# A change to a kernel

A Trainium2 kernel in Tile for eight cores. Each change is traced through the code before it is run; then its result is given, and at the end why.

## The inputs

From the reference program:

~~~python
kernel_name = 'mk_sandwich_d1_jaxref_r4_d23767'
_drawn_inputs = setup_float32
def setup_float32(seed: int=0):
    np.random.seed(seed)
    _w = jnp.asarray
    def _L0_attn_setup():
        import jax, jax.numpy as jnp
        import numpy as np
        def log_g(x):
            return jnp.where(x >= 0, jnp.log(jax.nn.relu(x) + 0.5), -jax.nn.softplus(-x))
        key = jax.random.key(0)
        k1, k2, k3 = jax.random.split(key, 3)
        B, S, D = (4, 1024, 512)
        D_INNER = int(D * 1.5)
        x = jax.random.normal(k1, (B, S, D), dtype=jnp.float32)
        w_hg = jax.random.normal(k2, (D, 2 * D_INNER), dtype=jnp.float32) * D ** (-0.5)
        w_out = jax.random.normal(k3, (D_INNER, D), dtype=jnp.float32) * D_INNER ** (-0.5)
        return {'x': x, 'w_hg': w_hg, 'w_out': w_out}
    _L0_attn_in = _L0_attn_setup()
    def _L0_ffn_setup():
        import jax, jax.numpy as jnp
        import numpy as np
        NUM_EXPERTS = 8
        TOP_K = 2
        EMB = 512
        MLP = 1024
        B, S = (4, 256)
        key = jax.random.key(0)
        ks = jax.random.split(key, 5)
        scale_x = 1.0
        return {'x': jax.random.normal(ks[0], (B, S, EMB), dtype=jnp.float32), 'gate_kernel': jax.random.normal(ks[1], (EMB, NUM_EXPERTS), dtype=jnp.float32) / np.sqrt(EMB), 'w0_kernel': jax.random.normal(ks[2], (NUM_EXPERTS, EMB, MLP), dtype=jnp.float32) / np.sqrt(EMB), 'w1_kernel': jax.random.normal(ks[3], (NUM_EXPERTS, EMB, MLP), dtype=jnp.float32) / np.sqrt(EMB), 'wo_kernel': jax.random.normal(ks[4], (NUM_EXPERTS, MLP, EMB), dtype=jnp.float32) / np.sqrt(MLP)}
    _L0_ffn_in = _L0_ffn_setup()
    _d = {'L0_attn_x': _L0_attn_in['x'], 'L0_attn_w_hg': _L0_attn_in['w_hg'], 'L0_attn_w_out': _L0_attn_in['w_out'], 'L0_ffn_gate_kernel': _L0_ffn_in['gate_kernel'], 'L0_ffn_w0_kernel': _L0_ffn_in['w0_kernel'], 'L0_ffn_w1_kernel': _L0_ffn_in['w1_kernel'], 'L0_ffn_wo_kernel': _L0_ffn_in['wo_kernel']}
    _x0 = _d['L0_attn_x']
    _d['L0_attn_x'] = jax.random.normal(jax.random.fold_in(jax.random.key(0), 1), (2, 1024, 512), dtype=_x0.dtype)
    del _x0
    return _d
def setup_float32(seed=0):
    import zlib
    import numpy as np
    out = dict(_drawn_inputs(seed))
    spreads = {}
    factors = {}
    for name, (base, spread) in spreads.items():
        noise = np.random.default_rng([zlib.crc32(name.encode()), seed]).standard_normal(out[name].shape)
        drawn = base * np.exp(spread * noise) if base else spread * noise
        out[name] = jnp.asarray(drawn.astype(out[name].dtype))
    for name, factor in factors.items():
        out[name] = (out[name] * factor).astype(out[name].dtype)
    return out
def setup_inputs():
    return {k: jnp.asarray(v).astype(jnp.bfloat16) for k, v in setup_float32(0).items()}
~~~

## The kernel

This version passes the check below.

~~~python
import numpy as np
from concourse import dve_ops, mybir
import concourse.bass as bass
from concourse.libnrt import PhysicalAddress, get_dma_mask_from_physical, logical_to_physical_core_id
BF = mybir.dt.bfloat16
F16 = mybir.dt.float16
F32 = mybir.dt.float32
I32 = mybir.dt.int32
U32 = mybir.dt.uint32
ALU = mybir.AluOpType
ACT = mybir.ActivationFunctionType
ET = mybir.EngineType
RG = [list(range(8))]
EPS = 1e-5
DEPTH = 4
NE = 4
W = 512
BIG = 3.38e38
LOADS = (9, 20)
YW = 384
def input_shard_spec():
    return {
        "L0_attn_x": ("core_a", ("core_b", "hbm"), None),
        "L0_ffn_w0_kernel": ("hbm", None, None),
        "L0_ffn_w1_kernel": ("hbm", None, None),
        "L0_ffn_wo_kernel": ("hbm", None, None),
    }
def kernel(tc, ins, outs):
    nc = tc.nc
    pe = nc.tensor
    x_in = ins["L0_attn_x"]
    whg_in = ins["L0_attn_w_hg"]
    wout_in = ins["L0_attn_w_out"]
    g_in = ins["L0_ffn_gate_kernel"]
    w0_in, w1_in, wo_in = ins["L0_ffn_w0_kernel"], ins["L0_ffn_w1_kernel"], ins["L0_ffn_wo_kernel"]
    out = outs[0]
    ctab = np.zeros((8, 20), np.float32)
    for c in range(8):
        for s in range(8):
            m = 1.0 if (s // 4 == c // 4 and s % 4 < c % 4) else 0.0
            ctab[c, s] = m
            ctab[c, 8 + s] = 1.0 - m
        ctab[c, 16:20] = NE * (c % 2) + np.arange(NE)
    ctab_t = nc.inline_tensor(ctab, name="ctab")
    sb_cm = tc.sbuf_pool(name="sb", bufs=1)
    sb = sb_cm.__enter__()
    at_cm = tc.sbuf_pool(name="at", bufs=1)
    ps_cm = tc.psum_pool(name="ps", bufs=1)
    ps = ps_cm.__enter__()
    at = at_cm.__enter__()
    chain = []
    def load(dst, src):
        d = nc.sync.dma_start(out=dst, in_=src)
        if len(chain) >= DEPTH:
            tc.add_manual_dep(d.ins, chain[-DEPTH].ins.name, mybir.DependencyInfo(mybir.DependencyClass.Sync, mybir.DependencyReason.DATA), reason="pace")
        chain.append(d)
    x_sb = sb.tile([128, 2, 512], BF, name="x_sb")
    nc.sync.dma_start(out=x_sb[:, 0], in_=x_in[0, 0:128])
    nc.scalar.dma_start(out=x_sb[:, 1], in_=x_in[0, 128:256])
    whg = at.tile([128, 4, 1536], BF, name="whg")
    whg_v = whg_in.rearrange("(k p) e -> p k e", p=128)
    for lo in (0, 384):
        nc.sync.dma_start(out=whg[:, :, lo:lo + 384], in_=whg_v[:, :, lo:lo + 384])
        nc.sync.dma_start(out=whg[:, :, 768 + lo:1152 + lo], in_=whg_v[:, :, 768 + lo:1152 + lo])
    wout = at.tile([128, 6, 512], BF, name="wout")
    nc.sync.dma_start(out=wout[:], in_=wout_in.rearrange("(k p) d -> p k d", p=128))
    gk = sb.tile([128, 4, 8], BF, name="gk")
    nc.sync.dma_start(out=gk[:], in_=g_in.rearrange("(k p) e -> p k e", p=128))
    pid = nc.sync.partition_id()
    cm = sb.tile([128, 20], F32, name="cm")
    nc.sync.dma_start(out=cm[:], in_=ctab_t[bass.ds(pid, 1), :].to_broadcast([128, 20]))
    wts, walls, pieces = [], [], []
    for e in range(NE):
        wall = sb.tile([128, 24, 512], BF, name=f"wall_{e}")
        walls.append(wall)
        w0 = wall[:, 0:8].rearrange("p (k a) m -> p k (a m)", a=2)
        w1 = wall[:, 8:16].rearrange("p (k a) m -> p k (a m)", a=2)
        wo = wall[:, 16:24]
        for dst, srcw in ((w0, w0_in[e]), (w1, w1_in[e]), (wo, wo_in[e])):
            n = dst.shape[1]
            sv = srcw.rearrange("(k p) m -> p k m", p=128)
            for q in range(4):
                pieces.append((dst[:, q * n // 4:(q + 1) * n // 4], sv[:, q * n // 4:(q + 1) * n // 4]))
        wts.append((w0, w1, wo))
    def load_weights(lo, hi, after=None):
        for i in range(lo, hi):
            load(*pieces[i])
            if after is not None:
                tc.add_manual_dep(chain[-1].ins, after.ins.name, mybir.DependencyInfo(mybir.DependencyClass.Sync, mybir.DependencyReason.DATA), reason="pace")
    load_weights(0, LOADS[0])
    hb = [ps.tile([128, 512], F32, name=f"hb{i}") for i in range(4)]
    yb = [ps.tile([128, 512], F32, name=f"yb{i}") for i in range(2)]
    G = ps.tile([128, 512], F32, name="G")
    CP = ps.tile([128, 512], F32, name="CP")
    H0 = CP[:].bitcast(F16)[:, 0:512].rearrange("p (a b) -> p a b", a=4)
    H = [H0, yb[1][:].bitcast(F16)[:, 0:512].rearrange("p (a b) -> p a b", a=4)]
    zb = sb.tile([128, 512], BF, name="zb")
    nc.vector.memset(zb[:], 0.0)
    def warm(n, rhs):
        for _ in range(n):
            pe.matmul(hb[3][:, 0:rhs.shape[1]], zb[:, 0:128], rhs, start=True, stop=True, skip_group_check=True)
    for z in (G, CP):
        pe.matmul(z[:], zb[:, 0:128], zb[:], start=True, stop=True, skip_group_check=True)
    warm(7, zb[:])
    tiny = sb.tile([128, 1], F32, name="tiny")
    nc.vector.memset(tiny[:], 0.0)
    epst = sb.tile([128, 1], F32, name="epst")
    nc.vector.memset(epst[:], EPS)
    nc.scalar.activation(tiny[:], tiny[:], ACT.Sqrt)
    ebase = sb.tile([128, 4], F32, name="ebase")
    nc.vector.memset(ebase[:], float(np.e))
    cx = sb.tile([128, 4, 5], F32, name="cx")
    c0 = sb.tile([128, 4, 5], F32, name="c0")
    nc.vector.memset(c0[:], 1.0)
    nc.vector.memset(c0[:, :, 0:1], 0.0)
    nc.vector.memset(cx[:], 0.0)
    mone = sb.tile([128, 4], F32, name="mone")
    nc.vector.memset(mone[:], -1.0)
    zeros = sb.tile([128, 256], F32, name="zeros")
    nc.vector.memset(zeros[:], 0.0)
    onesf = sb.tile([128, 9], F32, name="onesf")
    nc.vector.memset(onesf[:], 1.0)
    ones16 = sb.tile([128, 128], F16, name="ones16")
    nc.gpsimd.memset(ones16[:], 1.0)
    id16 = sb.tile([128, 128], F16, name="id16")
    nc.gpsimd.affine_select(out=id16[:], in_=ones16[:], pattern=[[-1, 128]], compare_op=ALU.is_equal, fill=0.0, base=0, channel_multiplier=1)
    ones = sb.tile([128, 128], BF, name="ones")
    nc.gpsimd.memset(ones[:], 1.0)
    tri = sb.tile([128, 128], BF, name="tri")
    nc.gpsimd.affine_select(out=tri[:], in_=ones[:], pattern=[[1, 128]], compare_op=ALU.is_gt, fill=0.0, base=0, channel_multiplier=-1)
    idb = sb.tile([128, 128], BF, name="idb")
    nc.gpsimd.affine_select(out=idb[:], in_=ones[:], pattern=[[-1, 128]], compare_op=ALU.is_equal, fill=0.0, base=0, channel_multiplier=1)
    def std(mv, nm):
        sd = sb.tile([128, 1], F32, name=f"sd_{nm}")
        nc.scalar.activation(sd[:], mv[:, 1:2], ACT.Sqrt, bias=epst[:])
        return sd
    def recip(sd, nm):
        rs = sb.tile([128, 1], F32, name=f"rs_{nm}")
        nc.vector.reciprocal(rs[:], sd[:])
        return rs
    def table(func, after):
        return nc.scalar.activation(tiny[:], after, func, scale=0.0, bias=epst[:])
    x1s = sb.tile([128, 2, 512], F32, name="x1s")
    x2n = sb.tile([128, 2, 512], F16, name="x2n")
    xpe = sb.tile([128, 2, 512], F16, name="xpe")
    ypo = sb.tile([128, 2, 512], BF, name="ypo")
    ype = sb.tile([128, 2, 512], BF, name="ype")
    xo = sb.tile([128, 2, 512], BF, name="xo")
    every = walls[0][:, 0:16].rearrange("p (r t) d -> p r t d", t=2)
    recv = sb.tile([48, 256], F16, name="recv")
    lgm = sb.tile([128, 2, 8], F32, name="lgm")
    lgo = sb.tile([128, 2, 8], F32, name="lgo")
    shift = sb.tile([128, 2], F32, name="shift")
    posm = sb.tile([128, 4, NE], F32, name="posm")
    w12 = sb.tile([128, 4, 2], F32, name="w12")
    slot = sb.tile([128, 4, 2], F32, name="slot")
    cnt_i = sb.tile([1, 16], I32, name="cnt_i")
    nc.vector.memset(cnt_i[:], 1)
    tch = sb.tile([128, 1], F32, name="tch")
    off_i = sb.tile([1, 24], I32, name="off_i")
    yp = [[sb.tile([128, 2, YW], BF, name=f"yp{h}{i}") for i in range(2)] for h in range(4)]
    mk = sb.tile([128, 4, NE], BF, name="mk")
    posf = sb.tile([128, 2], F32, name="posf")
    sA = sb.tile([128, 6, 9], F32, name="sA")
    sH = sb.tile([128, 6, 9], F32, name="sH")
    nc.vector.memset(sA[:], 0.0)
    nc.vector.memset(sH[:], 0.0)
    def to_pair(cc, dst, srcap, sem):
        for arm in tc.SwitchCoreId([ET.Pool], n=128):
            pa = PhysicalAddress.from_phys(arm.pa.phys ^ 1)
            cc.remote_dma(dst, srcap, remote_sem=sem, pid=pa.pnc, routing_id=pa.rid, dma_engine_mask=0xFFFF)
        cc.wait_inc(sem, 16, acquire=[dst])
    cc_cm = tc.collective(replica_groups=RG, shared_outs=[recv[:], xpe[:], lgo[:]], sems=3)
    cc = cc_cm.__enter__()
    xnT = at.tile([128, 4, 256], F16, name="xnT")
    xns = [sb.tile([128, 512], F16, name=f"xn{t}") for t in range(2)]
    sts = [sb.tile([128, 6], F32, name=f"st_x{t}") for t in range(2)]
    mvs = [sb.tile([128, 2], F32, name=f"mv_x{t}") for t in range(2)]
    def xnorm(t, rs):
        nc.vector.tensor_scalar(out=xns[t][:], in0=x_sb[:, t], scalar1=mvs[t][:, 0:1], scalar2=rs[:], op0=ALU.subtract, op1=ALU.mult)
        for k in range(4):
            pe.transpose(H[t][:, k], xns[t][:, k * 128:(k + 1) * 128], id16[:])
    with tc.manual_schedule(engines={ET.DVE}):
        nc.vector.bn_stats(sts[0][:], x_sb[:, 0])
        nc.vector.bn_aggr(mvs[0][:], sts[0][:])
        sd0 = std(mvs[0], "x0")
        nc.vector.bn_stats(sts[1][:], x_sb[:, 1])
        rx0 = recip(sd0, "x0")
        nc.vector.bn_aggr(mvs[1][:], sts[1][:])
        sd1 = std(mvs[1], "x1")
        xnorm(0, rx0)
        rx1 = recip(sd1, "x1")
        xnorm(1, rx1)
        for t in range(2):
            nc.vector.tensor_copy(xnT[:, :, t * 128:(t + 1) * 128], H[t])
    table(ACT.Sigmoid, sd1[:])
    hl = at.tile([128, 6, 256], F16, name="hl")
    Ac = at.tile([128, 6, 256], F16, name="Ac")
    with tc.sbuf_pool(name="sc", bufs=3) as sc:
        A_, S_, V_ = {}, {}, {}
        def scanA(j):
            nc.vector.tensor_tensor_scan(out=Ac[:, j], data0=A_[j][:], data1=zeros[:], initial=1.0, op0=ALU.mult, op1=ALU.add)
        def scanH(j):
            nc.vector.tensor_tensor_scan(out=hl[:, j], data0=A_[j][:], data1=V_[j][:], initial=0.0, op0=ALU.mult, op1=ALU.add)
        def gv(j):
            hg, sg, g = S_[j]
            if j in VEC:
                nc.vector.scalar_tensor_tensor(out=g[:], in0=hg[:, 0], scalar=0.5, in1=sg[:, 0], op0=ALU.add, op1=ALU.max)
            v = sc.tile([128, 256], F32, name="v")
            nc.gpsimd.tensor_tensor(out=v[:], in0=g[:], in1=sg[:, 1], op=ALU.mult)
            V_[j] = v
        VEC = (0, 4, 5)
        order = {0: ["A0", "g0"], 1: ["A1", "h0"], 2: ["A2", "h1"], 3: ["A3", "h2"], 4: ["g4", "A4"], 5: ["g5", "h3", "A5", "h4", "h5"]}
        with tc.manual_schedule(engines={ET.DVE}):
            for j in range(6):
                hg = hb[j % 4][:].rearrange("p (s c) -> p s c", s=2)
                for s in range(2):
                    for k in range(4):
                        pe.matmul(hg[:, s], whg[:, k, s * 768 + j * 128:s * 768 + (j + 1) * 128], xnT[:, k], start=(k == 0), stop=(k == 3), skip_group_check=True)
                a = sc.tile([128, 256], F32, name="a", bufs=6)
                nc.scalar.activation(a[:], hg[:, 1], ACT.Sigmoid, scale=-1.0)
                A_[j] = a
                sg = sc.tile([128, 2, 256], F32, name="sg")
                g = sc.tile([128, 256], F32, name="g")
                S_[j] = (hg, sg, g)
                if j not in VEC:
                    rl = sc.tile([128, 256], F32, name="rl")
                    ng = sc.tile([128, 256], F32, name="ng")
                    nc.scalar.activation(ng[:], hg[:, 0], ACT.Relu, scale=-1.0)
                    nc.scalar.activation(rl[:], hg[:, 0], ACT.Relu)
                    nc.scalar.activation(sg[:, 1], hg[:, 1], ACT.Sigmoid)
                    nc.scalar.activation(sg[:, 0], ng[:], ACT.Sigmoid, scale=-1.0)
                    nc.gpsimd.tensor_tensor(out=g[:], in0=rl[:], in1=sg[:, 0], op=ALU.add)
                    gv(j)
                else:
                    last_a = nc.scalar.activation(sg[:], hg, ACT.Sigmoid)
                for op in order[j]:
                    {"A": scanA, "h": scanH, "g": gv}[op[0]](int(op[1]))
    pe.transpose(H0[0:6, 0], Ac[:, :, 255], id16[:])
    pe.transpose(H0[0:6, 1], hl[:, :, 255], id16[:])
    endsT = sb.tile([6, 256], F16, name="endsT")
    ecp = nc.vector.tensor_copy(endsT[:], H0[0:6, 0:2].rearrange("p a b -> p (a b)"))
    warm(12, hl[:, 5])
    inc = cc.remote_dma_broadcast_einops(recv[:], endsT[:], remote_sem=cc.sems[0], repeat="R p f -> S (R p) f")
    cc.wait_inc(cc.sems[0], inc, acquire=[recv[:]])
    def later(ins_):
        tc.add_manual_dep(ins_.ins, ecp.ins.name, mybir.DependencyInfo(mybir.DependencyClass.Sync, mybir.DependencyReason.DATA), reason="idle time")
    iota1 = sb.tile([128, 512], F16, name="iota1")
    later(nc.gpsimd.iota(iota1[:], pattern=[[1, 512]], base=1, channel_multiplier=0, allow_small_or_imprecise_dtypes=True))
    sp = table(ACT.Sqrt, sd1[:])
    tc.add_manual_dep(sp.ins, last_a.ins.name, mybir.DependencyInfo(mybir.DependencyClass.Sync, mybir.DependencyReason.DATA), reason="table")
    for q in range(8):
        yz = nc.scalar.copy(yp[q // 2][q % 2][:].rearrange("p d s -> p (d s)").rearrange("p (a b) -> p a b", b=384), zb[:, 0:384].unsqueeze(1).to_broadcast([128, 2, 384]))
        tc.add_manual_dep(yz.ins, last_a.ins.name, mybir.DependencyInfo(mybir.DependencyClass.Sync, mybir.DependencyReason.DATA), reason="idle time")
    for t in range(2):
        for j in range(6):
            pe.matmul(yb[t][:], hl[:, j, t * 128:(t + 1) * 128], wout[:, j], start=(j == 0), stop=False, skip_group_check=True)
    for i in range(2):
        pe.transpose(H0[:, i, 0:48], recv[:, i * 128:(i + 1) * 128], id16[0:48, 0:48])
    for _ in range(4):
        pe.matmul(hb[3][:], recv[:, 0:128], zb[0:48, :], start=True, stop=True, skip_group_check=True)
    rv = [H0[:, i, 0:48].rearrange("p (r i) -> p i r", r=8) for i in range(2)]
    cm_m = cm[:, 0:8].unsqueeze(1).to_broadcast([128, 6, 8])
    cm_n = cm[:, 8:16].unsqueeze(1).to_broadcast([128, 6, 8])
    nc.vector.tensor_tensor(out=sA[:, :, 1:9], in0=rv[0], in1=cm_n, op=ALU.max)
    nc.vector.tensor_tensor(out=sH[:, :, 1:9], in0=rv[1], in1=cm_m, op=ALU.mult)
    hin = sb.tile([128, 6, 9], F32, name="hin")
    hs = nc.vector.tensor_tensor_scan(out=hin[:].rearrange("p a b -> p (a b)"), data0=sA[:].rearrange("p a b -> p (a b)"), data1=sH[:].rearrange("p a b -> p (a b)"), initial=0.0, op0=ALU.mult, op1=ALU.add)
    load_weights(LOADS[0], LOADS[1], hs)
    Ah = at.tile([128, 6, 256], F16, name="Ah")
    for j in range(6):
        if True:
            nc.vector.tensor_scalar(out=Ah[:, j], in0=Ac[:, j], scalar1=hin[:, j, 8:9], scalar2=None, op0=ALU.mult)
    for t in range(2):
        for j in range(6):
            pe.matmul(yb[t][:], Ah[:, j, t * 128:(t + 1) * 128], wout[:, j], start=False, stop=(j == 5), skip_group_check=True)
    warm(14, Ah[:, 5])
    x2T = at.tile([128, 2, 4, 128], F16, name="x2T")
    TB = [z[:].bitcast(F16)[:, 0:256].rearrange("p (a b) -> p a b", a=2) for z in (CP, G, hb[0], hb[1])]
    def tpose(t, h):
        for k in range(2):
            pe.transpose(TB[2 * t + h][:, k], x2n[:, t, (2 * h + k) * 128:(2 * h + k + 1) * 128], id16[:])
        (nc.scalar.copy if h == 0 else nc.vector.tensor_copy)(x2T[:, t, 2 * h:2 * h + 2], TB[2 * t + h])
    def logits(t):
        lp = (hb[2], yb[0])[t][:, 0:8]
        for k in range(4):
            pe.matmul(lp, x2T[:, t, k], gk[:, k], start=(k == 0), stop=(k == 3), skip_group_check=True)
        nc.scalar.copy(lgm[:, t], lp)
    def bn(t, srcap, nm):
        st = sb.tile([128, 6], F32, name=f"st_{nm}{t}")
        nc.vector.bn_stats(st[:], srcap)
        return st
    def ag(t, st, nm):
        mv = sb.tile([128, 2], F32, name=f"mv_{nm}{t}")
        nc.vector.bn_aggr(mv[:], st[:])
        return mv, std(mv, f"{nm}{t}")
    def resid(t, rs):
        nc.vector.scalar_tensor_tensor(out=x1s[:, t], in0=yb[t][:], scalar=rs[:], in1=x_sb[:, t], op0=ALU.mult, op1=ALU.add)
    def norm(t, mv2, rs2):
        nc.vector.tensor_scalar(out=x2n[:, t], in0=x1s[:, t], scalar1=mv2[:, 0:1], scalar2=rs2[:], op0=ALU.subtract, op1=ALU.mult)
    with tc.manual_schedule(engines={ET.DVE}):
        mo0, so0 = ag(0, bn(0, yb[0][:], "o"), "o")
        ro0 = recip(so0, "o0")
        bo1 = bn(1, yb[1][:], "o")
        resid(0, ro0)
        mo1, so1 = ag(1, bo1, "o")
        by0 = bn(0, x1s[:, 0], "y")
        ro1 = recip(so1, "o1")
        my0, sy0 = ag(0, by0, "y")
        resid(1, ro1)
        ry0 = recip(sy0, "y0")
        by1 = bn(1, x1s[:, 1], "y")
        my1, sy1 = ag(1, by1, "y")
        norm(0, my0, ry0)
        ry1 = recip(sy1, "y1")
        norm(1, my1, ry1)
        h0, h1 = (mo0, ro0), (mo1, ro1)
    to_pair(cc, xpe[:], x2n[:], cc.sems[1])
    nc.vector.tensor_copy(tch[:], iota1[:, 0:1])
    for t, hh in ((0, h0), (1, h1)):
        nc.gpsimd.tensor_tensor(out=shift[:, t:t + 1], in0=hh[0][:, 0:1], in1=hh[1][:], op=ALU.mult)
    with tc.manual_schedule(engines={ET.PE}):
        for t in range(2):
            for h in range(2):
                tpose(t, h)
        for t in range(2):
            logits(t)
    to_pair(cc, lgo[:], lgm[:], cc.sems[2])
    table(ACT.Silu, lgm[:, 1, 0:1])
    mx = sb.tile([128, 4, 8], F32, name="mx")
    ix = sb.tile([128, 4, 8], U32, name="ix")
    for t in range(4):
        lg = (lgm if t < 2 else lgo)[:, t % 2]
        mxi = nc.vector.max(mx[:, t], lg)
        nc.vector.max_index(ix[:, t], mx[:, t], lg)
    load_weights(LOADS[1], 12 * NE, mxi)
    dd = sb.tile([128, 4], F32, name="dd")
    nc.gpsimd.tensor_tensor(out=dd[:], in0=mx[:, :, 1], in1=mx[:, :, 0], op=ALU.subtract)
    nc.gpsimd.tensor_tensor(out=dd[:], in0=ebase[:], in1=dd[:], op=ALU.pow)
    den = sb.tile([128, 4], F32, name="den")
    nc.gpsimd.tensor_scalar(out=den[:], in0=dd[:], scalar1=1.0, scalar2=None, op0=ALU.add)
    nc.gpsimd.tensor_tensor(out=w12[:, :, 0], in0=den[:], in1=mone[:], op=ALU.pow)
    nc.gpsimd.tensor_tensor(out=w12[:, :, 1], in0=dd[:], in1=w12[:, :, 0], op=ALU.mult)
    mjj = sb.tile([128, 4, 2, NE], BF, name="mjj")
    nc.vector.tensor_tensor(out=mjj[:], in0=cm[:, 16:20].unsqueeze(1).unsqueeze(1).to_broadcast([128, 4, 2, NE]), in1=ix[:, :, 0:2].unsqueeze(3).to_broadcast([128, 4, 2, NE]), op=ALU.is_equal)
    nc.vector.tensor_tensor(out=mk[:], in0=mjj[:, :, 0], in1=mjj[:, :, 1], op=ALU.add)
    rr = G[:, 32:48].rearrange("p (t e) -> p t e", t=4)
    rp = G[:, 48:104].rearrange("p (t e) -> p t e", t=14)
    rf = G[:, 104:106]
    def count(o, w, i, start=False, stop=False):
        pe.matmul(o, w[:], i, start=start, stop=stop, skip_group_check=True)
    count(rr, tri, mk[:], start=True)
    count(rr[:, 1:4:2], ones, mk[:, 0:3:2], stop=True)
    count(rf, tri, mk[:, 2:4, 0], start=True)
    count(rf[:, 1:2], ones, mk[:, 2, 0:1])
    for i in range(2):
        count(rf, ones, mk[:, i, 0:1].to_broadcast([128, 2]), stop=(i == 1))
    for i in range(4):
        count(rp[:, 4], ones, mk[:, i], start=(i == 0), stop=(i == 3))
    for i in range(2):
        count(rp[:, 5:7], ones, mk[:, i:i + 3:2], start=(i == 0), stop=(i == 1))
    count(rp[:, 7:11], ones, mk[:], start=True, stop=True)
    for i in range(3):
        count(rp[:, 11 + i:14], ones, mk[:, i:i + 1].to_broadcast([128, 3 - i, NE]), start=(i == 0), stop=(i == 2))
    count(rp[:, 0:4], tri, mk[:], start=True, stop=True)
    nc.vector.tensor_scalar(out=cnt_i[:, 0:12].rearrange("p (k e) -> p k e", k=3), in0=rp[0:1, 4:7], scalar1=1.0, scalar2=None, op0=ALU.max)
    nc.vector.scalar_tensor_tensor(out=posm[:], in0=rr, scalar=1.0, in1=mk[:], op0=ALU.add, op1=ALU.mult)
    nc.vector.scalar_tensor_tensor(out=posf[:], in0=rf, scalar=1.0, in1=mk[:, 2:4, 0], op0=ALU.add, op1=ALU.mult)
    rsb = sb.tile([128, 14, NE], F32, name="rsb")
    xt = [x2n[:, 0], x2n[:, 1], xpe[:, 0], xpe[:, 1]]
    cc_cm.__exit__(None, None, None)
    at_cm.__exit__(None, None, None)
    ff_cm = tc.sbuf_pool(name="ff", bufs=2)
    ff = ff_cm.__enter__()
    srs = {}
    def counts(eng, cols, n, top, nm):
        regs = [eng.alloc_register(f"{nm}{i}") for i in range(n)]
        eng.load(regs, cnt_i[0:1, cols:cols + n])
        return [eng.snap(r, donate=True, min_val=1, max_val=top) for r in regs]
    def set_shapes(eng, first, cs):
        for i in range(0, len(cs), 4):
            rs_ = [eng.shape_register(first + i + q) for q in range(len(cs[i:i + 4]))]
            eng.move_shape(rs_, [[(1, c), (1, 1), (1, 1), (1, 1)] for c in cs[i:i + 4]])
            for q, sr in enumerate(rs_):
                srs[eng, first + i + q] = sr
    def shapes(eng, first, cols, n, top, nm):
        set_shapes(eng, first, counts(eng, cols, n, top, nm))
    def dyn(eng, i, ap):
        return ap.shape_from_register(srs[eng, i])
    pcs = counts(pe, 0, 12, W, "cntp")
    set_shapes(pe, 0, pcs[0:4])
    shapes(nc.scalar, 0, 0, 8, W, "cnta")
    aux = [yb[0], yb[1], G, CP]
    axn = [0]
    lb = hb
    lbn = [0]
    def onehot(e, t, P):
        o, i = P[t][:], iota1[:, 0:P[t].shape[1]]
        if e > 0:
            o, i = dyn(nc.vector, T(e, t // 2), o), dyn(nc.vector, T(e, t // 2), i)
        p = posf[:, t - 2:t - 1] if e == 0 and t > 1 else posm[:, t, e:e + 1]
        nc.vector.tensor_scalar(out=o, in0=i, scalar1=p, scalar2=None, op0=ALU.is_equal)
    def onehots():
        return [ff.tile([128, 256], BF, name=f"P{t}") for t in range(4)]
    def bank():
        axn[0] += 1
        return aux[axn[0] % 4]
    def gather(e, P, d):
        z = bank()
        for t in range(4):
            h = t // 2
            pe.matmul(dyn(pe, T(e, h), z[:, h * 256:(h + 1) * 256]), xt[t][:, d * 128:(d + 1) * 128], dyn(pe, T(e, h), P[t][:]), start=(t % 2 == 0), stop=(t % 2 == 1), skip_group_check=True)
        def evac():
            xg = xgs[e][d % 2]
            if d % 2 == 0:
                nc.scalar.activation(dyn(nc.scalar, T(e, 0), xg[:, d // 2, 0:256]), dyn(nc.scalar, T(e, 0), z[:, 0:256]), ACT.Copy)
                nc.scalar.copy(xg[:, d // 2, bass.ds(offa[st(2, e)], 256)], z[:, 256:512])
            else:
                nc.vector.tensor_copy(dyn(nc.vector, T(e, 0), xg[:, d // 2, 0:256]), dyn(nc.vector, T(e, 0), z[:, 0:256]))
                nc.vector.tensor_copy(xg[:, d // 2, bass.ds(offv[st(2, e)], 256)], z[:, 256:512])
        return evac
    def st(t, e):
        return 12 + 4 * (t - 1) + e
    def T(e, h=-1):
        return e + 4 * (h + 1)
    muls = []
    pend = []
    def flush():
        for f in pend:
            f()
        pend.clear()
    def L1(e, fill):
        w0, w1, _ = wts[e]
        hT = ff.tile([128, 8, W], BF, name="hT")
        for m in range(8):
            h = [lb[lbn[0] % 4], lb[(lbn[0] + 1) % 4]]
            lbn[0] += 2
            for s, wt in ((0, w0), (1, w1)):
                for k in range(4):
                    pe.matmul(dyn(pe, T(e), h[s][:]), wt[:, k, m * 128:(m + 1) * 128], dyn(pe, T(e), xgs[e][k % 2][:, k // 2]), start=(k == 0), stop=(k == 3), skip_group_check=True)
            sl_ = ff.tile([128, W], BF, name="sl", bufs=3)
            nc.scalar.activation(dyn(nc.scalar, T(e), sl_[:]), dyn(nc.scalar, T(e), h[0][:]), ACT.Silu)
            mul = nc.vector.custom_op(dve_ops.TENSOR_MUL_SAT, out=dyn(nc.vector, T(e), hT[:, m]), in0=dyn(nc.vector, T(e), sl_[:]), in1=dyn(nc.vector, T(e), h[1][:]), s0=BIG, s1=-BIG)
            muls.append(mul)
            flush()
            for f in fill.get(m, ()):
                r_ = f()
                if r_ is not None:
                    pend.append(r_)
        return hT
    def L2(e, hT, d):
        wo = wts[e][2]
        z = bank()
        for k in range(8):
            pe.matmul(dyn(pe, T(e), z[:]), wo[:, k, d * 128:(d + 1) * 128], dyn(pe, T(e), hT[:, k]), start=(k == 0), stop=(k == 7), skip_group_check=True)
        def evac(tiles=(2, 0, 3, 1)):
            cp, off = (nc.scalar.copy, offa) if d % 2 == 0 else (nc.vector.tensor_copy, offv)
            for t in tiles:
                o = slice(0, 128) if e == 0 else bass.ds(off[3 * t + e - 1], 128)
                i = slice(0, 128) if t == 0 else bass.ds(off[st(t, e)], 128)
                cp(yp[t][d % 2][:, d // 2, o], z[:, i])
        return evac
    P0 = [ff.tile([128, W], BF, name=f"Pf{t}", bufs=1) for t in range(4)]
    for t in range(4):
        onehot(0, t, P0)
    nc.vector.tensor_copy(rsb[:], rp)
    shapes(nc.vector, 0, 0, 12, W, "cntv")
    xgs = [[ff.tile([128, 2, W], BF, name=f"xg{i}", bufs=4) for i in range(2)] for _ in range(4)]
    g0 = [yb[0], yb[1], CP, hb[3]]
    for t in range(4):
        for d in range(4):
            pe.matmul(dyn(pe, T(0), g0[d][:]), xt[t][:, d * 128:(d + 1) * 128], dyn(pe, T(0), P0[t][:]), start=(t == 0), stop=(t == 3), skip_group_check=True)
    for d in range(4):
        nc.scalar.activation(dyn(nc.scalar, T(0), xgs[0][d % 2][:, d // 2]), dyn(nc.scalar, T(0), g0[d][:]), ACT.Copy)
    set_shapes(pe, 4, pcs[4:12])
    incl = sb.tile([128, 4, 5], F32, name="incl")
    def prep_offsets():
        nc.vector.tensor_copy(cx[:, :, 1:5], rsb[:, 7:11])
        nc.vector.tensor_tensor_scan(out=incl[:].rearrange("p a b -> p (a b)"), data0=c0[:].rearrange("p a b -> p (a b)"), data1=cx[:].rearrange("p a b -> p (a b)"), initial=0.0, op0=ALU.mult, op1=ALU.add)
        nc.vector.tensor_copy(off_i[:, 0:12].rearrange("p (a b) -> p a b", a=4), incl[0:1, :, 1:4])
        nc.vector.tensor_copy(off_i[:, 12:24].rearrange("p (a b) -> p a b", a=3), rsb[0:1, 11:14])
    def prep_slots():
        gs = sb.tile([128, 4, NE], F32, name="gs")
        nc.vector.scalar_tensor_tensor(out=gs[:], in0=rsb[:, 0:4], scalar=1.0, in1=incl[:, :, 0:4], op0=ALU.add, op1=ALU.add)
        gm = sb.tile([128, 4, 2, NE], F32, name="gm")
        nc.vector.tensor_tensor(out=gm[:], in0=gs[:].unsqueeze(2).to_broadcast([128, 4, 2, NE]), in1=mjj[:], op=ALU.mult)
        nc.vector.reduce_sum(slot[:].unsqueeze(3), gm[:], axis=mybir.AxisListType.X)
    def offsets(eng, cols, n, top, nm):
        rg = [eng.alloc_register(f"{nm}{e}") for e in range(n)]
        eng.load(rg, off_i[0:1, cols:cols + n])
        return [eng.snap(r, donate=True, min_val=0, max_val=top[i // 4]) for i, r in enumerate(rg)]
    offa, offv = [], []
    def prep_regs():
        offa.extend(offsets(nc.scalar, 0, 24, (256, 256, 256, 128, 256, 384), "offa"))
        offv.extend(offsets(nc.vector, 0, 24, (256, 256, 256, 128, 256, 384), "offv"))
    C = ff.tile([128, 4, 2, 128], F16, name="C", bufs=1)
    pas = {}
    def cmat(t):
        pa = ff.tile([128, 256], F16, name="pa", bufs=4)
        pb = ff.tile([128, 256], F16, name="pb", bufs=4)
        for j, q in enumerate((pa, pb)):
            nc.vector.tensor_scalar(out=q[:], in0=iota1[:, 0:256], scalar1=slot[:, t, j:j + 1], scalar2=w12[:, t, j:j + 1], op0=ALU.is_equal, op1=ALU.mult)
        nc.gpsimd.tensor_tensor(out=pa[:], in0=pa[:], in1=pb[:], op=ALU.add)
        pas[t] = pa
    order_t = (2, 0, 3, 1)
    def ctrans(i):
        z = bank()
        for q in range(4):
            pe.matmul(z[:, q * 128:(q + 1) * 128], pas[order_t[2 * i + q // 2]][:, (q % 2) * 128:(q % 2 + 1) * 128], idb[:], start=True, stop=True, skip_group_check=True)
        return lambda: nc.scalar.copy(C[:, 2 * i:2 * i + 2].rearrange("p t a b -> p (t a b)"), z[:])
    hts = []
    Ps = [P0, onehots(), None, None]
    prep_offsets()
    for t in range(4):
        onehot(1, t, Ps[1])
    ysl = walls[1][:, 0:8].rearrange("p (h s) d -> p h s d", h=4)
    acc = [z[:] for z in hb]
    def ytrans(t, sl, z):
        for d in range(4):
            pe.matmul(z[:, d * 128:(d + 1) * 128], yp[t][d % 2][:, d // 2, sl * 128:(sl + 1) * 128], idb[:], start=True, stop=True, skip_group_check=True)
        (nc.scalar.copy if sl % 2 == 0 else nc.vector.tensor_copy)(ysl[:, t, sl], z[:])
    def combine(t):
        for sl in range(2):
            pe.matmul(acc[t], C[:, order_t.index(t), sl], ysl[:, t, sl], start=(sl == 0), stop=False, skip_group_check=True)
    def idadd(t):
        pe.matmul(acc[t], idb[:], ype[:, t], start=False, stop=True, skip_group_check=True)
    groups = ((2,), (4, 6), (1, 3), (5, 7))
    ov = out.rearrange("b (q t p) d -> p (b q) t d", t=2, p=128)
    def finish():
        fs_, nbs, x2s = [], [], []
        def fnb(t):
            nb = sb.tile([128, 1], F32, name=f"nb{t}")
            nc.vector.scalar_tensor_tensor(out=nb[:], in0=fs_[t][0][:, 0:1], scalar=fs_[t][1][:], in1=shift[:, t:t + 1], op0=ALU.mult, op1=ALU.add)
            nbs.append(nb)
        def fx2(t):
            x2 = ff.tile([128, 512], F32, name="x2")
            nc.vector.scalar_tensor_tensor(out=x2[:], in0=acc[t], scalar=fs_[t][1][:], in1=x1s[:, t], op0=ALU.mult, op1=ALU.add)
            x2s.append(x2)
        def fxo(t):
            nc.vector.tensor_scalar(out=xo[:, t], in0=x2s[t][:], scalar1=nbs[t][:], scalar2=None, op0=ALU.subtract)
        for t in range(2):
            mf, sf = ag(t, bn(t, acc[t], "f"), "f")
            fs_.append((mf, recip(sf, f"f{t}")))
            fnb(t)
            fx2(t)
            fxo(t)
        for t in range(2):
            for arm in tc.SwitchCoreId([ET.Pool, ET.SP, ET.Activation], n=512):
                lgc = arm.logical
                r = lgc % 8
                par = arm.pa.node_id & 1
                phys = [logical_to_physical_core_id(lgc - r + q, par, trn_type="TRN2") for q in range(8)]
                bits = [bin(get_dma_mask_from_physical(phys[q], phys[0])).count("1") for q in range(1, 8)]
                if r:
                    pa_ = PhysicalAddress.from_phys(phys[0], node_id=arm.pa.node_id)
                    c2.remote_dma(every[:, r, t], xo[:, t], remote_sem=c2.sems[2 + 4 * t + [r in g for g in groups].index(True)], pid=pa_.pnc, routing_id=pa_.rid, dma_engine_mask=get_dma_mask_from_physical(arm.pa.phys, phys[0]))
                else:
                    nc.sync.dma_start(out=ov[:, 0, t], in_=xo[:, t])
                    for q, g in enumerate(groups):
                        part = slice(g[0], g[-1] + 1, 2)
                        c2.wait_inc(c2.sems[2 + 4 * t + q], sum(bits[r_ - 1] for r_ in g), acquire=[every[:, r_, t] for r_ in g])
                        (nc.sync if q < 2 else nc.scalar).dma_start(out=ov[:, part, t], in_=every[:, part, t])
    with tc.manual_schedule(engines={ET.PE, ET.DVE, ET.Activation}):
        for e in range(4):
            fill = {m: [] for m in range(8)}
            if e < 3:
                for d in range(4):
                    fill[d + (1 if e == 0 else 0)].append(lambda e=e, d=d: gather(e + 1, Ps[e + 1], d))
            if e > 0:
                for d in range(4):
                    fill[d // 2 if e == 3 else d + 4].append(lambda e=e, d=d: L2(e - 1, hts[e - 1], d))
            if e == 0:
                fill[0].append(prep_regs)
                fill[6].append(prep_slots)
            if e == 1:
                for t in range(4):
                    fill[t].append(lambda t=t: cmat(order_t[t]))
            if e < 2:
                Ps[e + 2] = onehots()
                for t in range(4):
                    fill[4 + t].append(lambda e=e, t=t: onehot(e + 2, t, Ps[e + 2]))
            if e == 2:
                c2_cm = tc.collective(replica_groups=RG, shared_outs=[ype[:], walls[0][:]], sems=10)
                c2 = c2_cm.__enter__()
                for i in range(2):
                    fill[2 + 3 * i].append(lambda i=i: ctrans(i))
            hts.append(L1(e, fill))
        flush()
        table(ACT.Sqrt, lgm[:, 1, 0:1])
        ev = [L2(3, hts[3], d) for d in range(4)]
        for f in ev:
            f()
        ytrans(2, 0, hb[0])
        ytrans(2, 1, hb[1])
        ytrans(0, 0, hb[3])
        ytrans(0, 1, bank())
        combine(2)
        nc.scalar.copy(ypo[:, 0], acc[2])
        ytrans(3, 0, bank())
        ytrans(3, 1, bank())
        combine(0)
        ytrans(1, 0, bank())
        ytrans(1, 1, bank())
        combine(3)
        nc.scalar.copy(ypo[:, 1], acc[3])
        to_pair(c2, ype[:, 0], ypo[:, 0], c2.sems[0])
        to_pair(c2, ype[:, 1], ypo[:, 1], c2.sems[1])
        idadd(0)
        combine(1)
        idadd(1)
        finish()
    c2_cm.__exit__(None, None, None)
    ff_cm.__exit__(None, None, None)
    ps_cm.__exit__(None, None, None)
    sb_cm.__exit__(None, None, None)
~~~

## The check

Each version is built for the chip and then run in the instruction-level simulator with its race detector on. The run must end, and the outputs must be finite and agree with the reference within bounds. A version can fail by a data race, a semaphore race, a deadlock, NaN or inf, wrong values, a read of memory that it has not written, or a refusal by the build. The simulator fills memory that was never written with NaN and refuses most reads of bytes that still belong to an earlier tile. Tile gives a tile its slot at its first write; tiles of one tag take their slots in the order in which the code first writes them, while other ready work may be reordered; a deadlock over slots is found when the kernel is built.

## Change 1, to the kernel above

~~~diff
--- before.py
+++ after.py
@@ -165,11 +165,12 @@
     sH = sb.tile([128, 6, 9], F32, name="sH")
     nc.vector.memset(sA[:], 0.0)
     nc.vector.memset(sH[:], 0.0)
-    def to_pair(cc, dst, srcap, sem):
+    def to_pair(cc, dst, srcap, sem, wait=True):
         for arm in tc.SwitchCoreId([ET.Pool], n=128):
             pa = PhysicalAddress.from_phys(arm.pa.phys ^ 1)
             cc.remote_dma(dst, srcap, remote_sem=sem, pid=pa.pnc, routing_id=pa.rid, dma_engine_mask=0xFFFF)
-        cc.wait_inc(sem, 16, acquire=[dst])
+        if wait:
+            cc.wait_inc(sem, 16, acquire=[dst])
     cc_cm = tc.collective(replica_groups=RG, shared_outs=[recv[:], xpe[:], lgo[:]], sems=3)
     cc = cc_cm.__enter__()
     xnT = at.tile([128, 4, 256], F16, name="xnT")
@@ -425,6 +426,7 @@
         return e + 4 * (h + 1)
     muls = []
     pend = []
+    late = []
     def flush():
         for f in pend:
             f()
@@ -508,6 +510,11 @@
         for q in range(4):
             pe.matmul(z[:, q * 128:(q + 1) * 128], pas[order_t[2 * i + q // 2]][:, (q % 2) * 128:(q % 2 + 1) * 128], idb[:], start=True, stop=True, skip_group_check=True)
         return lambda: nc.scalar.copy(C[:, 2 * i:2 * i + 2].rearrange("p t a b -> p (t a b)"), z[:])
+    def l2_fill(e, d):
+        f = L2(e - 1, hts[e - 1], d)
+        if e < 3 or d < 2:
+            return f
+        late.append(f)
     hts = []
     Ps = [P0, onehots(), None, None]
     prep_offsets()
@@ -538,13 +545,7 @@
             x2s.append(x2)
         def fxo(t):
             nc.vector.tensor_scalar(out=xo[:, t], in0=x2s[t][:], scalar1=nbs[t][:], scalar2=None, op0=ALU.subtract)
-        for t in range(2):
-            mf, sf = ag(t, bn(t, acc[t], "f"), "f")
-            fs_.append((mf, recip(sf, f"f{t}")))
-            fnb(t)
-            fx2(t)
-            fxo(t)
-        for t in range(2):
+        def send(t):
             for arm in tc.SwitchCoreId([ET.Pool, ET.SP, ET.Activation], n=512):
                 lgc = arm.logical
                 r = lgc % 8
@@ -560,6 +561,19 @@
                         part = slice(g[0], g[-1] + 1, 2)
                         c2.wait_inc(c2.sems[2 + 4 * t + q], sum(bits[r_ - 1] for r_ in g), acquire=[every[:, r_, t] for r_ in g])
                         (nc.sync if q < 2 else nc.scalar).dma_start(out=ov[:, part, t], in_=every[:, part, t])
+        for t in range(2):
+            mf = sb.tile([128, 2], F32, name=f"mv_f{t}")
+            nc.vector.bn_aggr(mf[:], bn(t, acc[t], "f")[:])
+            rs = sb.tile([128, 1], F32, name=f"rs_f{t}")
+            nc.gpsimd.tensor_scalar(out=rs[:], in0=mf[:, 1:2], scalar1=EPS, scalar2=-0.5, op0=ALU.add, op1=ALU.pow)
+            if t == 0:
+                c2.wait_inc(c2.sems[1], 16, acquire=[ype[:, 1]])
+                idadd(1)
+            fs_.append((mf, rs))
+            fnb(t)
+            fx2(t)
+            fxo(t)
+            send(t)
     with tc.manual_schedule(engines={ET.PE, ET.DVE, ET.Activation}):
         for e in range(4):
             fill = {m: [] for m in range(8)}
@@ -568,7 +582,7 @@
                     fill[d + (1 if e == 0 else 0)].append(lambda e=e, d=d: gather(e + 1, Ps[e + 1], d))
             if e > 0:
                 for d in range(4):
-                    fill[d // 2 if e == 3 else d + 4].append(lambda e=e, d=d: L2(e - 1, hts[e - 1], d))
+                    fill[d + (0 if e == 3 else 4)].append(lambda e=e, d=d: l2_fill(e, d))
             if e == 0:
                 fill[0].append(prep_regs)
                 fill[6].append(prep_slots)
@@ -586,10 +600,12 @@
                     fill[2 + 3 * i].append(lambda i=i: ctrans(i))
             hts.append(L1(e, fill))
         flush()
-        table(ACT.Sqrt, lgm[:, 1, 0:1])
+        for f in late:
+            f()
         ev = [L2(3, hts[3], d) for d in range(4)]
         for f in ev:
             f()
+        warm(2, zb[:])
         ytrans(2, 0, hb[0])
         ytrans(2, 1, hb[1])
         ytrans(0, 0, hb[3])
@@ -603,11 +619,11 @@
         ytrans(1, 1, bank())
         combine(3)
         nc.scalar.copy(ypo[:, 1], acc[3])
-        to_pair(c2, ype[:, 0], ypo[:, 0], c2.sems[0])
-        to_pair(c2, ype[:, 1], ypo[:, 1], c2.sems[1])
+        for t in range(2):
+            to_pair(c2, ype[:, t], ypo[:, t], c2.sems[t], False)
+        c2.wait_inc(c2.sems[0], 16, acquire=[ype[:, 0]])
         idadd(0)
         combine(1)
-        idadd(1)
         finish()
     c2_cm.__exit__(None, None, None)
     ff_cm.__exit__(None, None, None)
~~~

### Trace

1. The hunks, in order.
   - `to_pair` gains `wait=True`; its `wait_inc(sem, 16, acquire=[dst])` becomes conditional.
   - A list `late` is added.
   - `l2_fill(e, d)` wraps `L2(e - 1, ...)`; for e = 3 and d >= 2 the evacuation goes into `late`. This touches the `aux` banks and `yp`.
   - In `finish`, the switch body becomes `send(t)`, called inside the per-t loop. `ag`/`recip` give way to `bn_aggr` plus a GpSimd add/pow into `rs_f{t}`. `wait_inc(c2.sems[1])` and `idadd(1)` move between t = 0's statistics and `fnb(0)`.
   - The fill index for e = 3 changes from `d // 2` to `d`.
   - `table(ACT.Sqrt, ...)` goes and the `late` calls come in. `warm(2, zb[:])` is added before `ytrans`, writing `hb[3]`.
   - Both pair sends are issued first, then the wait on `sems[0]`.

2. Is a postponed bank overwritten before its evacuation? `aux` has four banks and `bank()` cycles through them. During e = 3 there is no gather (`if e < 3`) and no `ctrans` (`if e == 2`), so the only calls are `L2(2, d)` at m = 0, 1, 2, 3. Call these banks b0 to b3. The next four calls are `L2(3, d)`, which take b0 to b3 again. The evacuation of b0 is pended at m = 0 and flushed at m = 1; that of b1 is pended at m = 1 and flushed at m = 2. Those of b2 and b3 run in `for f in late: f()`, before the `L2(3, ...)` list is built. Each bank's read is therefore traced before its next write, and Tile orders the pair.

3. Can that form a cycle among the manually ordered engines? On PE, `L2(3, 2)` waits for the ScalarE copies of b2, and `L2(3, 3)` for the VectorE copies of b3. In their own queues those copies follow the Silu and multiply of L1(3), which need earlier PE matmuls. The late copies need L2(2) matmuls issued at m = 2 and 3. Every arrow points backward in program order.

4. Does the delay break the overwrite order in `yp`? Each evacuation writes a 128-wide window, and a later expert's window covers the tail left by an earlier one. For d = 2, expert 2 writes at `off[3*t+1]` and expert 3 at `off[3*t+2]`, both on ScalarE into `yp[t][0][:, 1]`. For d = 3 both are on VectorE into `yp[t][1][:, 1]`. `late` precedes `ev`, so expert 3 still writes last. The Trainium skill describes these two queues as strict FIFO, and Tile tracks the write pair as well. The values stay as before.

5. Does `l2_fill` return the right things? With e = 1 or 2 it returns f, which L1 appends to `pend`. With e = 3 and d = 2 it returns None, so `if r_ is not None` skips it. `hts[2]` was appended before L1(3) runs. `hT` has two buffers: L1(3) takes the slot of `hts[1]`, whose last readers, L2(1), were issued during e = 2. `hts[2]` keeps its slot until the `L2(2, 3)` matmuls. This place is clean.

6. `warm(2, zb[:])` writes `hb[3]`. Is live data there? L1(3) at m = 7 uses `hb[2]` and `hb[3]`, since lbn advances by 2 and 16 per expert is a multiple of 4. The multiply for m = 7 reads `hb[3]`, and `warm` carries a write-after-read dependency on it. L2(3) at k = 7 already needs that product, so nothing is delayed in a circle. The next writer is `ytrans(0, 0, hb[3])`, whose four column blocks start fresh. `zb` was cleared at the top and is never rewritten. The warm result is never read.

7. Who supplies `rs_f{t}`? The new line is `nc.gpsimd.tensor_scalar(out=rs[:], in0=mf[:, 1:2], scalar1=EPS, scalar2=-0.5, op0=ALU.add, op1=ALU.pow)`. Its input is an SBUF [128, 1] F32 written by `bn_aggr`, and its output is SBUF F32. No PSUM operand reaches GpSimd, the engine the skill bars from PSUM. Pow on this engine already appears as `tensor_tensor` with `ALU.pow`, and `tensor_scalar` appears for `den`; the combination with an immediate is the new form, and no printed rule excludes it. Variance plus 1e-5 is positive, so the power is finite and equals the former 1/sqrt. VectorE then reads `rs` in `fnb` and `fx2` through a tracked dependency.

8. Does removing the Sqrt table leave an activation without its set? The `std` calls for "f" went with it. What ScalarE still runs afterwards is `nc.scalar.copy`, and the skill says copy is filler in every set. The names `mv_f`, `rs_f` and `st_f` are each created once per t; `ag` and `recip` no longer create the first two.

9. Is every `ype` read still behind its wait? `to_pair(..., False)` runs for t = 0, 1; then `c2.wait_inc(c2.sems[0], 16, acquire=[ype[:, 0]])` precedes `idadd(0)`. In `finish` at t = 0, `c2.wait_inc(c2.sems[1], 16, acquire=[ype[:, 1]])` precedes `idadd(1)`. Each semaphore receives one transfer of 16 from the partner and has one wait of 16, so no other increment can satisfy it.

10. Could the partners block each other? Both sends stand before both waits in program order. They read only `ypo`, made from `acc[2]` and `acc[3]`, which is local work. Core c and c^1 each send both halves without needing a receipt, so both waits are met.

11. Accumulation groups: `acc[0]` = `hb[0]` gets combine(0), then `idadd(0)` with stop; `acc[1]` = `hb[1]` gets combine(1), then `idadd(1)`. `bn(0, acc[0])` reads `hb[0]` while `idadd(1)` may write `hb[1]`; the banks differ, so no collision arises. At t = 1, `bn(1, acc[1])` comes after `idadd(1)` in the trace and waits on it.

12. `send(0)` now precedes t = 1's arithmetic. `xo[:, 0]` is read by the transfer while `fxo(1)` writes `xo[:, 1]`; the byte ranges are disjoint. At core r = 0 the arms wait on `sems[2..5]` for seven peers' t = 0. If such waits hold GpSimd, `rs_f1` on core 0 runs later, but no peer needs core 0's t = 1: peers need only its pair sends, issued earlier. ScalarE has no compute left after `send(0)`. Peers proceed through t = 0 and t = 1 without waiting on core 0, so its `sems[6..9]` are also met.

13. Could t = 1 arrivals overwrite t = 0 data at core 0? The destinations are `every[:, r, t]`, distinct in t, with semaphores `2 + 4*t + q`. The reads `every[:, part, t]` follow the matching acquire. `walls[0]` was last read by expert 0's L1/L2, and c2 was opened over it at e = 2 as before.

14. Weighing: no fault came out of the banks, windows, semaphores or switch order. The riskiest new access is the postponed read of b2 and b3, closed by `for f in late: f()` standing before `ev = [L2(3, hts[3], d) ...]`. Next is `idadd(1)`, closed by the moved wait on `sems[1]`. What remains is the builder's acceptance of the GpSimd add/pow form and of the switch block between computations. The forecast is a pass.

Verdict before the run: it passes the check (chance of passing: 83 in 100).

### Result

The version was refused by the build.

~~~text
AssertionError: tensor_scalar on nc.gpsimd: op0=add and op1=pow must each be one of bypass, add, subtract, mult, max, min, is_equal, is_gt, is_ge, is_le, is_lt, the Pool engine's TENSOR_SCALAR op set (neuron-cc: NCC_IXCG966 "Instruction engine check failed (Pool)"; a bit-vector op pair is a Vector-engine-only form there, NCC_IBIR766). not_equal and the bit-vector ops run on nc.vector.tensor_scalar; divide, pow, mod and abs_max on neither engine's tensor_scalar
~~~

## Trying a fix

The message refuses `tensor_scalar` on `nc.gpsimd` with op0=add and op1=pow: each op must belong to Pool's listed set, and pow is on neither engine's `tensor_scalar`. The only such call is the one for `rs_f{t}` in `finish`, which the change added in place of `ag` and `recip`. Step 7 let it through by joining two separate forms: `den` uses `tensor_scalar` with add alone, while `dd` and `w12` use `tensor_tensor` with `ALU.pow`. No other printed `tensor_scalar` uses pow. A repair that keeps the change's removal of the Sqrt table load has to supply (variance + EPS) to the power -0.5 without the Sqrt activation. Splitting the call into those two printed forms, with a [128, 1] exponent tile of -0.5, does so and stays on GpSimd; moving it to VectorE would meet the same refusal.

~~~diff
--- before.py
+++ after.py
@@ -117,4 +117,6 @@
     mone = sb.tile([128, 4], F32, name="mone")
     nc.vector.memset(mone[:], -1.0)
+    mhalf = sb.tile([128, 1], F32, name="mhalf")
+    nc.vector.memset(mhalf[:], -0.5)
     zeros = sb.tile([128, 256], F32, name="zeros")
     nc.vector.memset(zeros[:], 0.0)
@@ -566,5 +568,6 @@
             nc.vector.bn_aggr(mf[:], bn(t, acc[t], "f")[:])
             rs = sb.tile([128, 1], F32, name=f"rs_f{t}")
-            nc.gpsimd.tensor_scalar(out=rs[:], in0=mf[:, 1:2], scalar1=EPS, scalar2=-0.5, op0=ALU.add, op1=ALU.pow)
+            nc.gpsimd.tensor_scalar(out=rs[:], in0=mf[:, 1:2], scalar1=EPS, scalar2=None, op0=ALU.add)
+            nc.gpsimd.tensor_tensor(out=rs[:], in0=rs[:], in1=mhalf[:], op=ALU.pow)
             if t == 0:
                 c2.wait_inc(c2.sems[1], 16, acquire=[ype[:, 1]])
~~~

Both GpSimd instructions now have forms that the passing kernel already builds, and the base stays positive. `mhalf` adds one [128, 1] tile, while the change dropped the two `sd_f` tiles, so the space total does not rise. Tile orders the in-place pair and the VectorE reads. The refusal may have hidden a later fault in the moved `wait_inc`, the postponed evacuations or `send(0)` before the second half; the trace found none, so a pass is likely. Chance of passing: 85 in 100.

The patched version passed the check.

The run confirms that the two split GpSimd forms build and that the whole patched version passes; it was not run on a chip. It does not test the two hunks apart. The patch cures the fault for the check: the refused form is gone and the quantity is the same. It gives up the single fused instruction, at the price of one more GpSimd instruction per `t` and one small tile. Adding EPS on VectorE is another place to mend.

## Why change 1 failed

The rule that decides the case is the build's own: both ops of a Pool `tensor_scalar` must come from the set that the message lists. Operand shapes, memory and ordering play no part. Before the change these lines were safe because the statistics took their root through `std` on ScalarE and `recip` on VectorE, and every power on GpSimd went through `tensor_tensor` with a tile in both operands.

On a chip. The build refuses this version, so no program exists and nothing reaches a chip.

The trace in hindsight. Step 7 visited the right line and closed it wrongly. It noted that "the combination with an immediate is the new form", then let it pass because "no printed rule excludes it", so the lack of a rule was taken as permission.

The printed code held a hint, not the rule. `nc.vector.memset(mone[:], -1.0)` builds a whole tile of -1.0 so that a reciprocal can be written as `tensor_tensor` pow, though an immediate exponent would be shorter if `tensor_scalar` took pow. Step 14 did list "the builder's acceptance of the GpSimd add/pow form" as open, yet the chance was set at 83. The patched version passed with the rest of the change in place, so the refusal hid no second fault that the check finds.

A slip of reasoning: step 12 weighs the `sems[2..5]` waits holding GpSimd. `wait_inc` by default holds no engine; later accesses to the acquired buffers wait. The conclusion there survives.

To carry over. When a change gives GpSimd's `tensor_scalar` a new op, check that op against the set the build allows for that instruction on Pool. The same op under `tensor_tensor` is no precedent: pow passes there and is refused in `tensor_scalar`.
